# A change to a kernel

A Trainium2 kernel in raw Bass. Each change is traced through the code before it is run; then its result is given, and at the end why.

## The inputs

From the reference program:

~~~python
kernel_name = 'mk_conv_attn_hybrid_d2_conv_nchw128_r2_04ec46'
~~~

The reference program's inputs, by name, type and shape:

~~~text
x: float32 [8, 64, 32, 32]
L0_conv_offset_w: float32 [18, 64, 3, 3]
L0_conv_offset_b: float32 [18]
L0_conv_weight: float32 [64, 64, 3, 3]
L0_conv_bias: float32 [64]
L1_attn_w_q: float32 [1024, 64]
L1_attn_w_k: float32 [1024, 64]
L1_attn_w_v: float32 [1024, 64]
L1_attn_w_o: float32 [64, 1024]
L1_ffn_sigma: float32 [16]
L1_ffn_phi: float32 [2048, 16]
L1_ffn_M_u: float32 [4, 3, 64, 64]
L1_ffn_M_phi_plus: float32 [4, 16, 64, 64]
L1_ffn_M_phi_minus: float32 [4, 16, 64, 64]
L1_ffn_log_weights: float32 [4]
L1_ffn_gumbel: float32 [4]
~~~

## The kernel

This version passes the check below. Parts that the changes do not touch are left out, as marked.

~~~python
from contextlib import ExitStack
import numpy as np
import concourse.bass as bass
from concourse import mybir
F32 = mybir.dt.float32
BF16 = mybir.dt.bfloat16
F32R = mybir.dt.float32r
I32 = mybir.dt.int32
ALU = mybir.AluOpType
ACT = mybir.ActivationFunctionType
AX = mybir.AxisListType
P = 128
B, C, H, W = 8, 64, 32, 32
S = H * W
G = B // 2
NT = S // P
# ... lines 17 to 21 left out
HEADS, E = 16, 64
# ... lines 23 to 37 left out
def wait_apart(eng, sem, value, apart):
    eng.wait_ge(sem, value)
    eng.sem_inc(apart, 1)
def open_memory(nc, ctx, stage):
    def sb(name, shape, dt=F32):
        return ctx.enter_context(nc.sbuf_tensor(f"{stage}_{name}", shape, dt))
# ... lines 44 to 48 left out
def offsets_stage(nc, m, d):
    with ExitStack() as ctx:
        sb, ps, sem = open_memory(nc, ctx, "offsets")
# ... lines 52 to 64 left out
        offS = sb("offS", [36, S])
# ... lines 66 to 81 left out
        s_dve = sem("dve")
        s_apart = sem("apart")
# ... lines 84 to 108 left out
        with nc.Block() as block:
            @block.sync
            def _(sp):
# ... lines 112 to 121 left out
                for corner in range(4):
                    shift = HP * (corner // 2) + corner % 2
                    for n, first in ((FRONT - shift, 0), (shift, FRONT - shift + B * PIX)):
# ... lines 125 to 127 left out
                with sp.Fori(0, G) as g:
                    sp.wait_ge(s_pixT, 3 * g + 3 + 3)
                    for corner in range(4):
                        shift = HP * (corner // 2) + corner % 2
                        rows = d.table[FRONT - shift:FRONT - shift + B * PIX].rearrange(
# ... lines 133 to 144 left out
            def _(dve):
                do = Chain(dve, s_dve)
# ... lines 147 to 159 left out
                do(dve.tensor_tensor(dev[:, :], dev[:, :], dev[:, :], ALU.mult))
# ... lines 161 to 166 left out
                do(dve.reciprocal(rstd[:, :], dev[:, :]))
                dve.wait_ge(s_const, 64)
                N = 11
                with dve.Fori(0, G) as g:
                    step = Chain(dve, s_dve, g * N + do.n)
                    dve.wait_ge(s_pixps, 3 * g + 3)
                    dve.tensor_scalar(xpad[:, 1:H + 1, 1:W + 1], m.X[:, g, :].rearrange("p (h w) -> p h w", h=H),
                                      mean[:, bass.ds(g, 1)], rstd[:, bass.ds(g, 1)], ALU.subtract,
                                      ALU.mult).then_inc(s_xpad, 1)
# ... lines 176 to 189 left out
                    step(dve.tensor_scalar(near_, far_, -1.0, 1.0, ALU.mult, ALU.add))
                    for cy, wy in ((0, near), (1, far)):
                        for cx, wx in ((0, near), (1, far)):
                            ins = dve.tensor_tensor(
                                m.Wc[:, g, :, :, :, 2 * cy + cx].rearrange("p t b k -> p (t b k)"),
                                wy[:, :, :, :, 0].rearrange("p t b k -> p (t b k)"),
                                wx[:, :, :, :, 1].rearrange("p t b k -> p (t b k)"), ALU.mult)
                    step(ins)
                    step(dve.scalar_tensor_tensor(
                        out=idxf[:, g, :, :, :].rearrange("p t b k -> p (t b k)"),
                        in0=fl[:, :, :, :, 0].rearrange("p t b k -> p (t b k)"), scalar=float(HP),
                        in1=fl[:, :, :, :, 1].rearrange("p t b k -> p (t b k)"), op0=ALU.mult, op1=ALU.add))
                    assert step.n == N
                do = Chain(dve, s_dve, G * N + do.n)
# ... lines 204 to 207 left out
            def _(pe):
# ... lines 209 to 214 left out
                with pe.Fori(0, G) as g:
# ... lines 216 to 234 left out
                    wait_apart(pe, s_offread, g + 1, s_apart)
# ... lines 236 to 239 left out
            def _(act):
# ... lines 241 to 243 left out
                with act.Fori(0, G) as g:
# ... lines 245 to 248 left out
                    for k, w, n in ((0, 4, P), (1, 4, P), (2, 1, P), (2, 1, PIX - (NCH - 1) * P)):
# ... lines 250 to 254 left out
                        ins = act.activation(pixT[0:n, first:first + w, :].rearrange("p a b -> p (a b)"),
                                             psP[0:n, k, (first % 4) * P:(first % 4 + w) * P], ACT.Copy)
                        if k < 2 or n < P:
                            ins.then_inc(s_pixT, 1)
def deform_stage(nc, m, d):
    with ExitStack() as ctx:
        sb, ps, sem = open_memory(nc, ctx, "deform")
# ... lines 262 to 299 left out
        s_dve = sem("dve")
        s_apart = sem("apart")
# ... lines 302 to 323 left out
        with nc.Block() as block:
# ... lines 325 to 347 left out
            def _(pool):
                with pool.Fori(0, G * NT) as it:
                    for r in range(2):
                        wait_apart(pool, s_gfree[r], it + 1, s_apart)
                        pool.tensor_copy(idx[:, r, :], m.IDX[:, it, r, :]).then_inc(s_idx, 1)
                        wait_apart(pool, s_idx, 2 * it + r + 1, s_apart)
# ... lines 354 to 359 left out
            def _(dve):
# ... lines 361 to 365 left out
                with dve.Fori(0, G) as g:
                    with dve.Fori(0, NT) as t:
                        for r in range(2):
                            it = g * NT + t
                            step = Chain(dve, s_dve, it * N + 2 * r)
                            dve.wait_ge(s_gath[r], 16 * K2 * it + 16 * K2)
                            v = gat[:, r, :, :, :].rearrange("p k q c -> p (k q) c")
                            w = m.Wc[:, g, t, r, :, :].rearrange("p k q -> p (k q)").unsqueeze(2).to_broadcast([P, 4 * K2, C])
                            step(dve.tensor_tensor(v, v, w, ALU.mult))
# ... lines 375 to 382 left out
                        step = Chain(dve, s_dve, it * N + 4)
# ... lines 384 to 387 left out
                        dve.sem_inc(s_apart, 1)
# ... lines 389 to 394 left out
                        step(dve.reciprocal(rstd[:, :], std[:, :]))
                        for r in range(2):
                            ins = dve.tensor_scalar(xn[:, r, :], m.T[:, 2 * g + (r + 1), t, :], mv[:, r, 0:1], rstd[:, r:r + 1],
                                                    ALU.subtract, ALU.mult)
# ... lines 399 to 409 left out
            def _(pe):
                pe.wait_ge(s_w, 48)
                with pe.Fori(0, G * NT) as it:
# ... lines 413 to 416 left out
                        for k in range(5):
                            w = P if k < 4 else C
                            ins = pe.transpose(psT[0:w, r, k // 4, (k % 4) * P:(k % 4) * P + P],
                                               smp[:, r, k * P:k * P + w], m.ident[:, :])
                        ins.then_inc(s_smpT, 1)
                        pe.wait_ge(s_evac, n + 3)
                        pe.wait_ge(s_xs, it + 1)
                        pe.wait_ge(s_out, n + 1)
                        for k in range(5):
                            w = P if k < 4 else C + 1
                            pe.matmul(psR[:, r, 0:C], smpT[0:w, r, k, :], convw[0:w, k, :], start=(k == 0), stop=False)
                        pe.matmul(psR[:, r, 0:C], xs[:, :], m.ident[:, C * r:C * r + C], start=False,
                                  stop=True).then_inc(s_res, 1)
                    wait_apart(pe, s_xn, it + 1, s_apart)
                    for r in range(2):
                        ins = pe.transpose(psX[0:C, r, :], xn[:, r, :], m.ident[:, :])
                    ins.then_inc(s_xnT, 1)
            @block.scalar
            def _(act):
                with act.Fori(0, G) as g:
                    with act.Fori(0, NT) as t:
                        it = g * NT + t
                        act.wait_ge(s_res, 2 * it + 2)
                        act.activation(xs[:, :], m.X[:, g, bass.ds(t * P, P)], ACT.Copy).then_inc(s_xs, 1)
                        for r in range(2):
                            n = it * 2 + r
                            act.wait_ge(s_smpT, n + 3)
                            act.wait_ge(s_res, n + 1)
                            act.activation(smpT[:, r, 0:4, :].rearrange("p k n -> p (k n)"), psT[:, r, 0, :], ACT.Copy)
                            act.activation(smpT[0:C, r, 4, :], psT[0:C, r, 1, 0:P], ACT.Copy).then_inc(s_evac, 1)
                        for r in range(2):
                            n = it * 2 + r
                            act.wait_ge(s_res, n + 3)
                            act.activation(m.T[:, g * 2 + (r + 1), t, :], psR[:, r, 0:C], ACT.Copy).then_inc(s_out, 1)
                        act.wait_ge(s_var, it + 1)
                        act.activation(std[:, :], var[:, :], ACT.Sqrt).then_inc(s_std, 1)
                        act.wait_ge(s_xnT, it + 1)
                        act.wait_ge(s_st, 16 * it + 16)
                        act.activation(xT[0:C, :, :], psX[0:C, :, :], ACT.Copy).then_inc(s_xh, 1)
STEPS = [(0,), (7, 6), (4, 5), (3,), (1,), (2,)]
NS = len(STEPS)
ROPE_OF = ((0, 0), (1, 0), (1, 1), (0, 1))
K_AT, Q_AT = (0, 3), (1, 2)
MAX_OF = {"a": [(0, 0, 1)], "b": [(1, 0, 2)], "c": [(2, 0, 3)], "d": [(3, 0, 4)],
          "e": [(4, 0, 4)], "f": [(5, 0, 4)], "g": [(6, 0, 4)], "h": [(7, 0, 4)],
          "i": [(5, 4, 2)], "j": [(4, 4, 1), (6, 4, 3)], "k": [(7, 4, 4)]}
UNITS = {
    0: [[("rope", 0), ("rope", 1)],
        [("rope", 2), ("rope", 3)],
        [],
        [("max", "d")],
        [("max", "a")],
        [("max", "b"), ("max", "g"), ("max", "f"), ("out",), ("max", "e")]],
    1: [[("max", "c")],
        [("max", "i"), ("max", "h")],
        [("max", "j"), ("max", "k")],
        [("out",), ("row",)],
        [],
        []],
}
def uppers_of(name):
    i, k0, _ = MAX_OF[name][-1]
    return max(K_AT[k0 // 4], Q_AT[i // 4])
PAIR_MAX = [u for half in range(2) for units in UNITS[half] for u in units if u[0] == "max"]
FIRST_USE = {next(u for u in PAIR_MAX if uppers_of(u[1]) >= r): r
             for r in sorted({uppers_of(u[1]) for u in PAIR_MAX})}
def half_steps(half):
    steps = [j for j, tiles in enumerate(STEPS) if any(t // 4 == half for t in tiles)]
    return steps[0], steps[-1]
HALF_STEPS = [half_steps(half) for half in range(2)]
POOL_ORDER = [("add", 0), ("add", 1), ("lower", 0), ("add", 2), ("lower", 1), ("add", 3), ("lower", 2), ("lower", 3), ("token", 0), ("token", 1)]
BODY_HEADS = 4
UPPER_AT = {1: [0, 1], 3: [2], 5: [3]}
SLOTS = 3
PV_LAG = 2
KQ_COPIES = 16 * (2 * 6 + 2 * 4)
PV_AT = {(0, "end"): -2, (1, "after"): -1, (2, "after"): 0, (3, "after"): 1, (4, "end"): 2, (5, "after"): 3}
LEAVE_AT = 1
ORDER = [(h, j, u) for h in range(BODY_HEADS) for j in range(NS) for u in [("S", j)] + UNITS[h % 2][j]]
AHEAD = [(2, NS - 1, ("rope", r)) for r in range(4)] + \
# ... lines 497 to 503 stand in the diff
ACT_BODY, DVE_BODY = reads_before(ORDER, N_BODY, True), reads_before(ORDER, N_BODY, False)
def columns(step):
    tiles = STEPS[step]
    if len(tiles) == 1:
        width = S - P * tiles[0]
        lead = HB - width // 2 if width > HB else 0
        return lead, [(tiles[0], P * tiles[0], lead, lead + width)]
    if tiles[0] > tiles[1]:
        return P, [(tiles[0], S - 2 * P, 0, 2 * P), (tiles[1], P * tiles[1], 2 * P, 2 * P + S - P * tiles[1])]
    first = S - P * tiles[0]
    return 0, [(tiles[0], P * tiles[0], 0, first), (tiles[1], P * tiles[1], first, first + S - P * tiles[1])]
def by_bank(first, end):
    return [(max(first, c), min(end, c + HB)) for c in range(0, S, HB) if max(first, c) < min(end, c + HB)]
def widths(step):
    return sum(S - P * j for j in STEPS[step])
def place(head, unit):
    return [(h, u) for h, _, u in ORDER].index((head, unit))
def places(kind):
    return [i for i, (_, _, u) in enumerate(ORDER) if u[0] == kind]
def attention_stage(nc, m, d):
    NIT = B * HEADS // BODY_HEADS
    CB = HEADS // BODY_HEADS
    poff, pstep, ptot = {}, [], 0
    for tiles in STEPS:
        if tiles[0] % 4 == 3:
            ptot += P
        pstep.append(ptot)
        for j in tiles:
            poff[j] = ptot
            ptot += S - P * j
    with ExitStack() as ctx:
        sb, ps, sem = open_memory(nc, ctx, "attention")
        xb = sb("xb", [P, 2, S], F32R)
        wt = sb("wt", [P, 2, 2, 4, P], F32R)
        xt = sb("xt", [P, NT, P], F32R)
        wo = sb("wo", [P, HEADS, E + 1])
        cosT = sb("cosT", [P, S])
        sinT = sb("sinT", [P, S])
        KA = sb("KA", [P, 4, S], F32R)
        QA = sb("QA", [P, 4, S], F32R)
        KB = sb("KB", [P, 4, S], F32R)
        QB = sb("QB", [P, 4, S], F32R)
        tA = sb("tA", [P, 2, HB])
        tB = sb("tB", [P, 2, HB])
        qk = sb("qk", [P, 2, HB])
        nat_h = sb("nat_h", [P, 4, HB], F32R)
        nat_l = sb("nat_l", [P, 4, HB], F32R)
        probs = sb("probs", [P, 2, S])
        probs_h = sb("probs_h", [P, ptot], F32R)
        probs_l = sb("probs_l", [P, ptot], F32R)
        yT = sb("yT", [P, 2, S])
        scaled = sb("scaled", [P, 2, NT, C])
# ... lines 556 to 562 stand in the diff
        wvd = yT[0:C, :, :].rearrange("p a (h n) -> p (a h) n", n=P)
        wv = tA[0:C, :, :].rearrange("p a (h n) -> p (a h) n", n=C)
        wod = tB[0:C, :, :].rearrange("p a (h n) -> p (a h) n", n=C)
        pss = ps("pss", [P, SLOTS, S])
        psY = ps("psY", [P, S])
        s_const = sem("const")
        s_init = sem("init")
        s_zero = sem("zero")
        s_ones = sem("ones")
        s_apart = sem("apart")
        s_in = [sem("in0"), sem("in1")]
        s_full = sem("full")
        s_act = sem("act")
        s_dve = sem("dve")
        s_wv = sem("wv")
        s_diff = sem("diff")
        s_wvo = sem("wvo")
        s_xt = [sem("xt0"), sem("xt1")]
        s_pv = sem("pv")
        s_lo = sem("lo")
        s_sum = sem("sum")
        s_H = sem("H")
        s_mx = sem("mx")
        s_row = sem("row")
        s_dup = sem("dup")
        s_low = sem("low")
        s_ql = sem("ql")
        s_rec = sem("rec")
        s_T = sem("T")
        s_y = sem("y")
        with nc.Block() as block:
            @block.sync
            def _(sp):
                sp.dma_start(wv[:, :, :], d.wv).then_inc(s_wv, 16)
                sp.dma_start(wod[:, :, :], d.wo).then_inc(s_wv, 16)
                sp.dma_start(cosT[:, :], d.cos).then_inc(s_const, 16)
                sp.dma_start(sinT[:, :], d.sin).then_inc(s_const, 16)
                sp.dma_start(mask_f[:, :, :], d.masks).then_inc(s_const, 16)
                sp.wait_ge(s_wv, 32)
                sp.wait_ge(s_const, 48)
            @block.tensor
            def _(pe):
                pe.wait_ge(s_diff, 3)
                for h in range(HEADS):
                    ins = pe.matmul(pss[:, 0, C * h:C * h + C], wvd[:, h, :], wod[:, h, :], start=True, stop=True)
                ins.then_inc(s_wvo, 1)
            @block.scalar
            def _(act):
                act.wait_ge(s_init, 2)
                act.wait_ge(s_wvo, 1)
                act.activation(wo[:, :, 0:E], pss[:, 0, :].rearrange("p (h e) -> p h e", h=HEADS), ACT.Copy).then_inc(s_wvo, 1)
            @block.gpsimd
            def _(pool):
                pool.memset(wo[:, :, :], 0.0).then_inc(s_init, 1)
                pool.wait_ge(s_init, 1)
                pool.memset(wo[0:1, :, E:E + 1], 1.0).then_inc(s_init, 1)
                pool.memset(probs_l[:, :].bitcast(F32), 0.0).then_inc(s_ones, 1)
                pool.memset(probs_h[:, :].bitcast(F32), 1.0).then_inc(s_ones, 1)
                pool.wait_ge(s_ones, 2)
                for j in (3, 7):
                    pool.memset(probs_h[:, poff[j] - P:poff[j]].bitcast(F32), 0.0).then_inc(s_ones, 1)
            @block.vector
            def _(dve):
                dve.memset(wvd[:, :, :], 0.0).then_inc(s_diff, 1)
                dve.wait_ge(s_wv, 32)
                dve.wait_ge(s_diff, 1)
                for n in range(2):
                    dve.tensor_tensor(wvd[:, :, C * n + 1:C * n + C], wv[:, :, 1:C],
                                      wv[:, :, 0:1].to_broadcast([C, HEADS, C - 1]), ALU.subtract).then_inc(s_diff, 1)
                for t in (QB, KB):
                    dve.memset(t[E:P, 0:4:2, :].bitcast(F32), 0.0)
                    dve.memset(t[0:E, 1:4:2, :].bitcast(F32), 0.0).then_inc(s_zero, 1)
                dve.wait_ge(s_zero, 2)
                dve.memset(KB[E:E + 2, 0:4:2, :].bitcast(F32), 1.0)
                dve.memset(KB[0:2, 1:4:2, :].bitcast(F32), 1.0).then_inc(s_zero, 1)
                dve.tensor_copy(identb[:, :], m.ident[:, :]).then_inc(s_zero, 1)
                dve.wait_ge(s_const, 48)
                dve.tensor_copy(mask_b[:, :, :], mask_f[:, :, :]).then_inc(s_zero, 1)
                dve.sem_inc(s_lo, 2 + NS)
                dve.sem_inc(s_sum, 2)
                dve.sem_inc(s_H, 2)
                dve.sem_inc(s_T, 2)
        with nc.Block() as block:
            @block.sync
            def _(sp):
# ... lines 648 to 651 left out
                def copy(pp, r, done):
# ... lines 653 to 655 left out
                    for n in range(2):
                        rows, others = slice(E * n, E * n + E), slice(E * (1 - n), E * (1 - n) + E)
# ... lines 658 to 661 left out
                    for n in range(2):
                        rows, others = slice(E * n, E * n + E), slice(E * (1 - n), E * (1 - n) + E)
# ... lines 664 to 669 left out
                def row(pp, count):
                    wait_apart(sp, s_act, count, s_apart)
                    for n in range(2):
                        at = E * (1 - n)
# ... lines 674 to 683 left out
                sp.wait_ge(s_full, 4)
                load(0, 0, 2)
                row(0, ACT_AHEAD)
                rope1, rope0 = places("rope")[3::4]
                row1, row0 = [reads_before(ORDER, i + 1, True) for i in places("row")]
                free1, free0 = [reads_before(ORDER, [o[0] for o in ORDER].index(h), True) for h in (0, 2)]
                with sp.Fori(0, B) as b:
                    with sp.Fori(0, CB) as c:
                        it = b * CB + c
                        for pp, last_rope, free, last_row in ((1, rope1, free1, row1), (0, rope0, free0, row0)):
                            wait_apart(sp, s_act, it * ACT_BODY + (ACT_AHEAD + free), s_apart)
                            for r in range(4):
                                copy(pp, r, 8 * it + 4 * (2 - pp))
                            sp.wait_ge(s_full, it * N_BODY + (N_AHEAD + last_rope + 1))
                            cc = c + (2 - pp)
                            load(pp, (b + cc // CB) % B, (cc % CB) * 2 + pp)
                            row(pp, it * ACT_BODY + (ACT_AHEAD + last_row))
                    for half in range(2):
                        sp.wait_ge(s_pv, BODY_HEADS * NS * CB * b + (BODY_HEADS * NS * CB + HALF_STEPS[half][1] + 1))
                        tokens(half, (b + 1) % B)
                sp.wait_ge(s_in[0], 32 * NIT + 64)
                sp.wait_ge(s_in[1], 32 * NIT + 32)
                sp.wait_ge(s_dup, KQ_COPIES * (2 * NIT + 1))
                sp.wait_ge(s_ql, 64 * (2 * NIT + 1))
                sp.wait_ge(s_row, 32 * (2 * NIT + 1))
                for half in range(2):
                    sp.wait_ge(s_xt[half], 16 * B + 16)
            @block.tensor
            def _(pe):
                def unit(h, u, slot, it, head=None):
                    kind = u[0]
                    out = pss[:, slot, :]
                    k = h // 2
                    pp = 1 - k
                    if kind == "S":
# ... lines 719 to 731 left out
                    elif kind == "max":
# ... lines 733 to 735 left out
                        for i, k0, nk in MAX_OF[u[1]]:
                            q, kt = (i % 4) * P, (k0 % 4) * P
                            width = max(nk * P, 2 * P)
                            for n in range(2):
                                rows = slice(E * n, E * n + E)
# ... lines 741 to 744 left out
                            if k0 + nk == i + 1:
                                for a in range(2):
                                    for n in range(2):
                                        rows = slice(E * n, E * n + E)
# ... lines 749 to 751 left out
                    elif kind == "row":
# ... lines 753 to 762 left out
                    elif kind == "out":
                        project(out, (h - 1) % 2, BODY_HEADS * it + h + 1, head)
                        return
                    ins.then_inc(s_full, 1)
                def project(out, buffer, count, head):
                    pe.wait_ge(s_y, count)
                    for t in range(NT):
                        ins = pe.matmul(out[:, t * P:t * P + E + 1], yT[:, buffer, t * P:(t + 1) * P], wo[:, head, :],
                                        start=True, stop=True)
                    ins.then_inc(s_full, 1)
                keys = [kt_ for tiles in STEPS for kt_ in tiles]
                last_key = [kt_ for kt_ in keys if kt_ < 4][-1], keys[-1]
                def pv(it, h, j, b=None):
                    pe.wait_ge(s_lo, BODY_HEADS * NS * it + NS * h + j + 3 + NS)
                    if j == 0 and (h >= 0):
                        pe.wait_ge(s_y, BODY_HEADS * it + h + 1)
                    for half in range(2):
                        if h == 0 and j == HALF_STEPS[half][0]:
                            pe.wait_ge(s_xt[half], 16 * b + 16)
                    for kt_ in STEPS[j]:
                        q = poff[kt_] - P * kt_
                        for a, (cols, pr) in enumerate(((P, probs_h), (C, probs_l))):
                            for c0, c1 in by_bank(P * kt_, S):
                                c0 = min(c0, c1 - 2 * P)
                                ins = pe.matmul(psY[0:cols, c0:c1], xt[:, kt_, 0:cols], pr[:, q + c0:q + c1],
                                                start=(a == 0 and j == 0),
                                                stop=(a == 1 and kt_ == last_key[c1 // HB - 1]),
                                                skip_group_check=True)
                    ins.then_inc(s_pv, 1)
                def pv_due(it, n, place, b):
                    h, j, _ = ORDER[n]
                    if (j, place) in PV_AT:
                        step = PV_AT[j, place]
                        pv(it, h - (step < 0), step % NS, b)
                for n, (h, _, u) in enumerate(AHEAD):
                    if n >= SLOTS:
                        by_act = AHEAD[n - SLOTS][2][0] in BY_ACT
                        pe.wait_ge(s_act if by_act else s_dve, reads_before(AHEAD, n - SLOTS, by_act) + 1)
                    unit(h, u, n % SLOTS, -1)
                    if n == 3:
                        pe.wait_ge(s_xt[0], 16)
                        pe.wait_ge(s_xt[1], 16)
                        for j in range(NS - PV_LAG):
                            pv(0, -1, j)
                with pe.Fori(0, B) as b:
                    with pe.Fori(0, CB) as c:
                        it = b * CB + c
                        for n, (h, j, u) in enumerate(ORDER):
                            pv_due(it, n, "before" if u[0] == "S" else None, b)
                            if n >= SLOTS:
                                by_act = ORDER[n - SLOTS][2][0] in BY_ACT
                                count = reads_before(ORDER, n - SLOTS, by_act) + 1
                                pe.wait_ge(s_act if by_act else s_dve,
                                           it * (ACT_BODY if by_act else DVE_BODY) + ((ACT_AHEAD if by_act else DVE_AHEAD) + count))
                            elif n == 0:
                                pe.wait_ge(s_act, it * ACT_BODY + ACT_AHEAD)
                                pe.wait_ge(s_dve, it * DVE_BODY + DVE_AHEAD)
                            unit(h, u, (N_AHEAD + n) % SLOTS, it, (BODY_HEADS * c + HEADS - 1) % HEADS if h == 0 else BODY_HEADS * c + (h - 1))
                            pv_due(it, n, "after" if u[0] == "S" else None, b)
                            pv_due(it, n, "end" if n + 1 == N_BODY or ORDER[n + 1][2][0] == "S" else None, b)
                for j in range(NS - PV_LAG, NS):
                    pv(NIT, -1, j)
                pe.wait_ge(s_act, NIT * ACT_BODY + ACT_AHEAD)
                pe.wait_ge(s_dve, NIT * DVE_BODY + DVE_AHEAD)
                project(pss[:, 0, :], 1, BODY_HEADS * NIT + 1, HEADS - 1)
            @block.scalar
            def _(act):
                def leave(it, h):
                    act.wait_ge(s_pv, BODY_HEADS * NS * it + NS * h + 2 * NS)
                    act.activation(yT[:, h % 2, :], psY[:, :], ACT.Copy).then_inc(s_y, 1)
                def unit(h, u, slot, n, it):
                    if u[0] == "S":
                        j = u[1]
                        width = widths(j)
                        lead, _ = columns(j)
                        act.wait_ge(s_full, n + 1)
                        act.wait_ge(s_lo, BODY_HEADS * NS * it + NS * h + j + 1 + NS)
                        act.activation(probs[:, j % 2, 0:width], pss[:, slot, lead:lead + width], ACT.Exp,
                                       scale=float(E) ** -0.5)
                        act.wait_ge(s_pv, BODY_HEADS * NS * it + NS * h + j + 1)
                        act.activation(probs_h[:, pstep[j]:pstep[j] + width], pss[:, slot, lead:lead + width], ACT.Exp,
                                       scale=float(E) ** -0.5).then_inc(s_act, 1)
# ... lines 845 to 850 stand in the diff
                    act.wait_ge(s_sum, 4 * pair + r + 3)
                    act.activation(nat_h[:, r, :], qk[:, r % 2, :], ACT.Copy).then_inc(s_H, 1)
                for n, (h, _, u) in enumerate(AHEAD):
                    if n in (4, 5):
                        for r in (2 * (n - 4), 2 * (n - 4) + 1):
                            upper(r, 0)
                    unit(h, u, n % SLOTS, n, -1)
                with act.Fori(0, NIT) as it:
                    for n, (h, j, u) in enumerate(ORDER):
                        unit(h, u, (N_AHEAD + n) % SLOTS, it * N_BODY + (N_AHEAD + n), it)
                        if u[0] == "S" and j == LEAVE_AT:
                            leave(it, h - 1)
                        if h % 2 == 0 and ORDER[n + 1][2][0] == "S":
# ... lines 864 to 878 stand in the diff
                    if u[0] == "max":
                        first = 0
                        for i, k0, nk in MAX_OF[u[1]]:
                            scores = pss[:, slot, :].rearrange("p (n c) -> p n c", n=2)[:, :, first:first + nk * P]
                            ins = dve.tensor_reduce(mx_far[:, :, i - 4] if k0 else mx[:, :, i], scores, AX.X, ALU.max)
                            first += nk * P
                        ins.then_inc(s_dve, 1)
                        if u == PAIR_MAX[-1]:
                            dve.wait_ge(s_dve, seen)
                            dve.tensor_tensor(mx[:, :, NT // 2:NT], mx[:, :, NT // 2:NT], mx_far[:, :, :],
                                              ALU.max).then_inc(s_mx, 1)
                    if u[0] == "rope":
                        r = u[1]
                        c = ROPE_OF[r][1]
                        cols = slice(c * HB, (c + 1) * HB)
                        dve.wait_ge(s_sum, R + r + 1)
                        dve.tensor_tensor(tA[:, r % 2, :], pss[:, slot, 0:HB], cosT[:, cols], ALU.mult)
# ... lines 896 to 902 stand in the diff
                    with dve.Fori(0, CB) as c:
                        it = b * CB + c
                        for n, (h, j, u) in enumerate(ORDER):
                            unit(h, u, (N_AHEAD + n) % SLOTS, it * N_BODY + (N_AHEAD + n), 8 * it + (4 * (h // 2) + 4),
                                 it * DVE_BODY + (DVE_AHEAD + reads_before(ORDER, n + 1, False)), BODY_HEADS * it + h)
                            if n + 1 == N_BODY or ORDER[n + 1][2][0] == "S":
                                at = reads_before(ORDER, ORDER.index((h, j, ("S", j))), True) + 1
                                dve.wait_ge(s_act, it * ACT_BODY + (ACT_AHEAD + at))
# ... lines 911 to 918 stand in the diff
                    if not isinstance(pair, int) or 4 * pair + r > 1:
                        wait_apart(pool, s_low, 4 * pair + (r - 1), s_apart)
                    pool.wait_ge(s_dve, read)
                    pool.tensor_tensor(qk[:, r % 2, :], tA[:, r % 2, :], tB[:, r % 2, :], ALU.add).then_inc(s_sum, 1)
                def lower(r, pair):
                    if not isinstance(pair, int) or pair:
                        wait_apart(pool, s_ql if ROPE_OF[r][0] else s_dup, (64 if ROPE_OF[r][0] else KQ_COPIES) * pair, s_apart)
                    wait_apart(pool, s_sum, 4 * pair + r + 3, s_apart)
                    pool.wait_ge(s_H, 4 * pair + r + 3)
                    pool.tensor_tensor(nat_l[:, r, :], qk[:, r % 2, :], nat_h[:, r, :].bitcast(F32),
# ... lines 929 to 935 stand in the diff
                outs = places("out")
                for kind, r in POOL_ORDER:
                    if kind == "add":
                        add(r, r + 1, 0)
                    elif kind == "lower":
                        lower(r, 0)
                with pool.Fori(0, B) as b:
                    with pool.Fori(0, CB) as c:
                        it = b * CB + c
                        for k in range(2):
                            pair = 2 * it + (k + 1)
                            for kind, r in POOL_ORDER:
                                if kind == "add":
                                    add(r, it * DVE_BODY + (DVE_AHEAD + reads_before(ORDER, place(2 * k, ("rope", r)) + 1, False)), pair)
                                elif kind == "lower":
# ... lines 951 to 957 stand in the diff
LN_AT = 8
PHI = HB + 2 * P
def spectral_stage(nc, m, d):
    with ExitStack() as ctx:
        sb, ps, sem = open_memory(nc, ctx, "spectral")
        mix = sb("mix", [P, KF, NSC, 2, 2, C], F32R)
        mixu = sb("mixu", [P, 2, NSC, 3, P])
        sig = sb("sig", [P, KF])
        stats = sb("stats", [P, NT, 2, 6])
        mv = sb("mv", [P, NT, 2, 2])
        var = sb("var", [P, NT, 2])
        std = sb("std", [P, NT, 2])
        rstd = sb("rstd", [P, NT, 2])
        un = sb("un", [P, NT, 2, C])
        s_ln = sem("ln")
        s_var = sem("var")
        s_std = sem("std")
        s_un = sem("un")
        s_phi = sem("phi")
        s_small = sem("small")
        s_part = sem("part")
        s_cum = sem("cum")
        s_mh = sem("mh")
        s_w = sem("w")
        s_zero = sem("zero")
        s_dve = sem("dve")
        s_apart = sem("apart")
        s_sq = sem("sq")
        s_ex = sem("ex")
        def norm(dve, g, count):
            step = Chain(dve, s_ln, 4 * count)
            for t in range(NT):
                for b in range(2):
                    ins = dve.bn_stats(stats[:, t, b, :], m.T[:, 2 * g + (1 + b), t, :])
            step(ins)
            dve.sem_inc(s_apart, 1)
            for t in range(NT):
                for b in range(2):
                    ins = dve.bn_aggr(mv[:, t, b, :], stats[:, t, b, :])
            step(ins)
            step(dve.tensor_scalar(var[:, :, :], mv[:, :, :, 1], LN_EPS, None, ALU.add))
            dve.sem_inc(s_var, 1)
            dve.wait_ge(s_std, count + 1)
            step(dve.reciprocal(rstd[:, :, :], std[:, :, :]))
            for t in range(NT):
                for b in range(2):
                    ins = dve.tensor_scalar(un[:, t, b, :], m.T[:, 2 * g + (1 + b), t, :], mv[:, t, b, 0:1],
                                            rstd[:, t, b:b + 1], ALU.subtract, ALU.mult)
            ins.then_inc(s_un, 1)
        def std_of(act, count):
            act.wait_ge(s_var, count)
            act.activation(std[:, :, :], var[:, :, :], ACT.Sqrt).then_inc(s_std, 1)
        with ExitStack() as pre:
            sbp, _, _ = open_memory(nc, pre, "mixing")
            mp = sbp("mp", [P, NSC, KF, C])
            mm = sbp("mm", [P, NSC, KF, C])
            mu = sbp("mu", [P, NSC, 3, C])
            part = sbp("part", [P, 2, KF, C])
            cum = sbp("cum", [P, 2, KF, C])
            phif = sbp("phif", [P, KF * 2 * PHI // P])
            phis = sbp("phis", [P, 2, KF * 2 * PHI // P], F32R)
            cumu = sbp("cumu", [P, 3, C])
            lw = sbp("lw", [P, NSC])
            gum = sbp("gum", [P, NSC])
            top = sbp("top", [P, 2])
            soft = sbp("soft", [P, NSC])
            hard = sbp("hard", [P, NSC])
            eq = sbp("eq", [P, NSC])
            open_ = sbp("open_", [P, 1])
            w = sbp("w", [P, NSC])
            sig4 = sbp("sig4", [P, KF])
            with nc.Block() as block:
                @block.sync
                def _(sp):
                    sp.dma_start(lw[:, :], d.logw.partition_broadcast(P)).then_inc(s_small, 16)
                    sp.dma_start(gum[:, :], d.gumbel.partition_broadcast(P)).then_inc(s_small, 16)
                    sp.dma_start(sig[:, :], d.sigma.partition_broadcast(P)).then_inc(s_small, 16)
                    sp.dma_start(phif[:, :], d.phi.rearrange("k o n -> (k o n)").rearrange("(p n) -> p n", p=P)).then_inc(s_phi, 16)
                    for h in range(2):
                        rows = slice(C * h, C * h + C)
                        sp.dma_start(mp[rows], d.mpp).then_inc(s_w, 16)
                        sp.dma_start(mm[rows], d.mpm).then_inc(s_w, 16)
# ... lines 1040 to 1057 left out
                def _(act):
# ... lines 1059 to 1065 left out
                    for n in range(2 * NSC):
                        i, odd = divmod(n, 2)
                        act.wait_ge(s_cum, n + 1)
                        act.activation(mix[:, :, i, odd, 0, :], cum[:, odd], ACT.Copy).then_inc(s_mh, 1)
                @block.vector
                def _(dve):
                    do = Chain(dve, s_dve)
# ... lines 1073 to 1084 left out
                    do(dve.reciprocal(top[:, 1:2], top[:, 0:1]))
                    do(dve.tensor_scalar(soft[:, :], soft[:, :], top[:, 1:2], None, ALU.mult))
# ... lines 1087 to 1089 left out
                    for i in range(NSC):
                        do(dve.tensor_tensor(hard[:, i:i + 1], eq[:, i:i + 1], open_[:, :], ALU.mult))
# ... lines 1092 to 1101 left out
                    for n in range(2 * NSC):
                        i, odd = divmod(n, 2)
                        dve.wait_ge(s_part, n + 1)
                        if i:
                            dve.scalar_tensor_tensor(out=cum[:, odd], in0=part[:, odd], scalar=w[:, i:i + 1],
                                                     in1=cum[:, odd], op0=ALU.mult, op1=ALU.add).then_inc(s_cum, 1)
                        else:
                            dve.tensor_scalar(cum[:, odd], part[:, odd], w[:, 0:1], None, ALU.mult).then_inc(s_cum, 1)
                        if odd:
                            if i:
                                do(dve.scalar_tensor_tensor(out=cumu[:, :, :], in0=mu[:, i], scalar=w[:, i:i + 1],
                                                            in1=cumu[:, :, :], op0=ALU.mult, op1=ALU.add))
                            else:
                                do(dve.tensor_scalar(cumu[:, :, :], mu[:, i], w[:, 0:1], None, ALU.mult))
# ... lines 1116 to 1124 left out
        uT = sb("uT", [P, 2 + S])
# ... lines 1126 to 1139 left out
        s_full = sem("full")
# ... lines 1141 to 1150 left out
        with nc.Block() as block:
# ... lines 1152 to 1156 left out
            def _(dve):
                dve.memset(uT[:, 0:2], 0.0).then_inc(s_zero, 1)
                dve.sem_inc(s_full, 8)
# ... lines 1160 to 1163 left out
        with nc.Block() as block:
            @block.sync
            def _(sp):
                with sp.Fori(0, G) as g:
                    for k in range(KF):
                        sp.wait_ge(s_full, 64 * g + 4 * k + 4)
# ... lines 1170 to 1187 left out
            def _(pe):
                with pe.Fori(0, G) as g:
                    def conv(k):
                        pe.wait_ge(s_tz[k % 2], 64 * KF // 2 * g + 64 * (k // 2) + 64)
                        for e in range(4):
# ... lines 1193 to 1203 left out
                            ins.then_inc(s_full, 1)
# ... lines 1205 to 1253 left out
            def _(act):
                with act.Fori(0, G) as g:
                    act.wait_ge(s_uTps, g + 1)
                    act.activation(uT[:, 2:2 + S], psE[:, 0:2, :].rearrange("p a n -> p (a n)"), ACT.Copy).then_inc(s_uT, 1)
                    act.wait_ge(s_upps, g + 1)
                    act.activation(up[:, 0, :, :, :].rearrange("p a b n -> p (a b n)"),
                                   psE[:, 2:4, :].rearrange("p a n -> p (a n)"), ACT.Copy).then_inc(s_up, 1)
                    for k in range(KF):
                        act.wait_ge(s_mix, KF * g + k + 1)
                        for e in range(4):
                            act.wait_ge(s_full, 64 * g + 4 * k + e + 9)
                            for b in range(2):
                                rows = slice(C * b, C * b + C)
                                ins = act.activation(eo[rows, k % 2, e // 2, e % 2, b, :], psE[rows, e, :], ACT.Copy,
                                                     scale=sig[rows, k:k + 1])
# ... lines 1269 to 1272 left out
                    act.activation(low[:, :], acc[C:P, :], ACT.Copy).then_inc(s_low, 1)
            @block.vector
            def _(dve):
                with dve.Fori(0, G) as g:
# ... lines 1277 to 1281 left out
                    for k in range(KF):
                        for e in range(4):
                            dve.wait_ge(s_hi, 64 * g + 4 * k + e + 1)
                            for b in range(2):
                                rows, other = slice(C * b, C * b + C), slice(C * (1 - b), C * (1 - b) + C)
                                ins = dve.scalar_tensor_tensor(
                                    out=eo[other, k % 2, e // 2, e % 2, b, :], in0=psE[rows, e, :], scalar=sig[rows, k:k + 1],
                                    in1=eo[rows, k % 2, e // 2, e % 2, b, :].bitcast(F32), op0=ALU.mult, op1=ALU.subtract)
# ... lines 1290 to 1300 left out
def program(nc, a, out):
# ... lines 1302 to 1310 left out
    d.table = nc.dram_tensor("table", (FRONT + B * PIX, 4, C), F32).ap()
    d.xn = nc.dram_tensor("xn", (B, P, S), F32).ap()
    d.xt = nc.dram_tensor("xt", (B, P, NT, P), F32).ap()
# ... lines 1314 to 1316 left out
    with ExitStack() as ctx:
        sb, ps, sem = open_memory(nc, ctx, "kept")
        m.ident = sb("ident", [P, P])
        m.T = sb("T", [P, B + 1, NT, C])
        with ExitStack() as conv:
            sbc, _, _ = open_memory(nc, conv, "conv")
            m.X = sbc("X", [P, G, S])
# ... lines 1324 to 1329 left out
def constants():
# ... lines 1331 to 1339 left out
    angle = np.power(10000.0, 2.0 * np.arange(E // 2) / E).astype(f)
    theta = (np.arange(S, dtype=f)[:, None] * angle[None, :]).astype(np.float64)
    cos = np.cos(theta).astype(f).T
    sin = np.sin(theta).astype(f).T
    feat = np.arange(P) % E
# ... lines 1345 to 1352 left out
    for half in range(2):
        rows = np.arange(E * half, E * half + E)
# ... lines 1355 to 1360 left out
def layouts(i):
# ... lines 1362 to 1367 left out
    phi = i["L1_ffn_phi"][:S].reshape(HB, 2, KF).transpose(2, 1, 0)
    return dict(
# ... lines 1370 to 1375 left out
        wv=t(wv.reshape(HEADS, E, C).transpose(1, 0, 2)),
        wo=t(i["L1_attn_w_o"].T.reshape(HEADS, E, C).transpose(1, 0, 2)),
# ... lines 1378 to 1381 left out
def kernel(**inputs):
# ... lines 1383 to 1388 left out
    out = nc.dram_tensor("out", (B, C, H, W), F32, kind="ExternalOutput").ap()
# ... lines 1390 to 1392 left out
~~~

## The check

Each version is built for the chip and then run in the instruction-level simulator with its race detector on. The run must end, and the outputs must be finite and agree with the reference within bounds. A version can fail by a data race, a semaphore race, a deadlock, NaN or inf, wrong values, a read of memory that it has not written, or a refusal by the build. The simulator fills memory that was never written with NaN and refuses most reads of bytes that still belong to an earlier tile. The race detector takes semaphore waits and drains, with what follows from them, as order. Queue order serves between TensorE's matmuls and transposes, except in the row-tile case below; on another engine it does not order a compute instruction's write after an earlier compute instruction's read, whatever the distance. It also counts as data races, when nothing orders them, two engines on one PSUM bank and 32-partition quadrant, reads included; two matmuls from different row tiles of one tiling mode into one bank and quadrant; and two Pool instructions in which different Q7 cores both read or both write the same 16 partitions, the cores being counted from each operand's start partition. A wait on an engine's compute instruction covers its earlier compute instructions. Most reads of SBUF or PSUM bytes last written under another tensor's name are refused, padding included.

## Change 1, to the kernel above

~~~diff
--- before.py
+++ after.py
@@ -497,7 +497,7 @@
         [(3, NS - 1, u) for u in PAIR_MAX + [("row",)]]
 N_BODY, N_AHEAD = len(ORDER), len(AHEAD)
 assert N_BODY % SLOTS == 0
-BY_ACT = ("S", "row")
+BY_ACT = ("S", "row", "out")
 def reads_before(units, n, by_act):
     return sum((u[0] in BY_ACT) == by_act for _, _, u in units[:n])
 ACT_AHEAD, DVE_AHEAD = reads_before(AHEAD, N_AHEAD, True), reads_before(AHEAD, N_AHEAD, False)
@@ -556,7 +556,7 @@
         mx = sb("mx", [P, 2, NT])
         mx_far = sb("mx_far", [P, 2, NT // 2])
         rows_b = sb("rows_b", [2 * NT, P], F32R)
-        rec = sb("rec", [P, NT])
+        rec = sb("rec", [P, 2, NT])
         identb = sb("identb", [P, P], BF16)
         mask_f = qk[:, :, :].rearrange("p a n -> p (a n)")[:, 0:5 * P].rearrange("p (a n) -> p a n", n=P)
         mask_b = sb("mask_b", [P, 5, P], BF16)
@@ -845,6 +845,15 @@
                     if u[0] == "row":
                         act.wait_ge(s_full, n + 1)
                         act.activation(rows_b[:, :], pss[0:2 * NT, slot, 0:P], ACT.Copy, scale=-1.0).then_inc(s_act, 1)
+                    if u[0] == "out":
+                        scale_out(slot, h % 2, BODY_HEADS * it + h)
+                def scale_out(slot, buffer, before):
+                    out = pss[:, slot, :].rearrange("p (t c) -> p t c", t=NT)
+                    wait_apart(act, s_T, before + 1, s_apart)
+                    act.wait_ge(s_rec, before + 1)
+                    for t in range(NT):
+                        ins = act.activation(scaled[:, buffer, t, :], out[:, t, 0:E], ACT.Copy, scale=rec[:, buffer, t:t + 1])
+                    ins.then_inc(s_act, 1)
                 def upper(r, pair):
                     if not isinstance(pair, int) or pair:
                         wait_apart(act, s_dup, KQ_COPIES * pair, s_apart)
@@ -864,15 +873,14 @@
                             for r in UPPER_AT.get(j, []):
                                 upper(r, 2 * it + (h // 2 + 1))
                 leave(NIT, -1)
+                scale_out(0, 0, BODY_HEADS * NIT)
             @block.vector
             def _(dve):
-                def scale_out(slot, buffer, before):
+                def invert_sums(slot, n, buffer, before):
                     out = pss[:, slot, :].rearrange("p (t c) -> p t c", t=NT)
-                    dve.reciprocal(rec[:, :], out[:, :, E]).then_inc(s_rec, 1)
                     wait_apart(dve, s_T, before + 1, s_apart)
-                    dve.wait_ge(s_rec, before + 1)
-                    dve.tensor_tensor(scaled[:, buffer, :, :], out[:, :, 0:E],
-                                      rec[:, :].unsqueeze(2).to_broadcast([P, NT, E]), ALU.mult).then_inc(s_dve, 1)
+                    dve.wait_ge(s_full, n + 1)
+                    dve.reciprocal(rec[:, buffer, :], out[:, :, E]).then_inc(s_rec, 1)
                 def unit(h, u, slot, n, R, seen, before=None):
                     if u[0] not in BY_ACT:
                         dve.wait_ge(s_full, n + 1)
@@ -896,7 +904,7 @@
                         dve.tensor_tensor(tB[:, r % 2, :], pss[:, slot, HB:2 * HB], sinT[:, cols],
                                           ALU.mult).then_inc(s_dve, 1)
                     if u[0] == "out":
-                        scale_out(slot, h % 2, before)
+                        invert_sums(slot, n, h % 2, before)
                 for n, (h, _, u) in enumerate(AHEAD):
                     unit(h, u, n % SLOTS, n, 0, reads_before(AHEAD, n + 1, False))
                 with dve.Fori(0, B) as b:
@@ -911,8 +919,7 @@
                                 cols = slice(pstep[j], pstep[j] + widths(j))
                                 dve.tensor_tensor(probs_l[:, cols], probs[:, j % 2, 0:widths(j)],
                                                   probs_h[:, cols].bitcast(F32), ALU.subtract).then_inc(s_lo, 1)
-                dve.wait_ge(s_full, N_AHEAD + N_BODY * NIT + 1)
-                scale_out(0, 0, BODY_HEADS * NIT)
+                invert_sums(0, N_AHEAD + N_BODY * NIT, 0, BODY_HEADS * NIT)
             @block.gpsimd
             def _(pool):
                 def add(r, read, pair):
@@ -929,7 +936,7 @@
                                        ALU.subtract).then_inc(s_low, 1)
                 def add_out(read, buffer, image, before):
                     wait_apart(pool, s_T, before + 2, s_apart)
-                    wait_apart(pool, s_dve, read, s_apart)
+                    wait_apart(pool, s_act, read, s_apart)
                     t = m.T[:, image, :, :].rearrange("p t c -> p (t c)")
                     pool.tensor_tensor(t, t, scaled[:, buffer, :, :].rearrange("p t c -> p (t c)"),
                                        ALU.add).then_inc(s_T, 1)
@@ -951,7 +958,7 @@
                                     lower(r, pair)
                                 else:
                                     h = 2 * k + r
-                                    add_out(it * DVE_BODY + (DVE_AHEAD + reads_before(ORDER, outs[h], False) + 1), h % 2,
+                                    add_out(it * ACT_BODY + (ACT_AHEAD + reads_before(ORDER, outs[h], True) + 1), h % 2,
                                             b + (c + CB - 1) // CB if h == 0 else b + 1, BODY_HEADS * it + h)
                 add_out(NIT * DVE_BODY + (DVE_AHEAD + 1), 0, B, BODY_HEADS * NIT)
 SEGMENTS = [(0, 64, 3), (64, 128, 2), (128, 256, 1), (256, 512, 0)]
~~~

### Trace

1. The diff, hunk by hunk.
 - `BY_ACT` gains "out". Every count built with `reads_before` changes: `ACT_BODY`, `DVE_BODY`, and the waits on `s_act` and `s_dve`.
 - `rec` goes from `[P, NT]` to `[P, 2, NT]`, indexed by head parity.
 - ACT's `unit` gains an "out" branch and a new `scale_out`. It waits on `s_T` and `s_rec`, reads `pss` and `rec`, writes `scaled`, and increments `s_act`.
 - ACT's tail gains `scale_out(0, 0, BODY_HEADS * NIT)`.
 - DVE's `scale_out` becomes `invert_sums`, which waits on `s_T` and `s_full`, writes `rec` and increments `s_rec`. It no longer increments `s_dve`.
 - DVE's "out" branch and tail call `invert_sums`. The tail's separate `s_full` wait moves inside it.
 - Pool's `add_out` waits on `s_act` in place of `s_dve`.
 - The `add_out` call in the loop is recounted in `ACT_BODY`. The tail call `add_out(NIT * DVE_BODY + (DVE_AHEAD + 1), ...)` is context and is unaltered.

2. The constants. `STEPS` has 6 entries and `BODY_HEADS` is 4, so `ORDER` holds 24 "S" units. An even head adds 4 ropes, 6 max (d, a, b, g, f, e) and 1 out. An odd head adds 5 max (c, i, h, j, k), 1 out and 1 row. The body is 24 + 2·(11 + 7) = 60, a multiple of `SLOTS`. Under the new `BY_ACT`, ACT's share is 24 S + 2 row + 4 out = 30, and DVE's is 8 rope + 22 max = 30. Before the change they were 26 and 34. `AHEAD` is 4 ropes, 11 max and 1 row, which is 16 units: `ACT_AHEAD` = 1 and `DVE_AHEAD` = 15. `NIT` = 8·16/4 = 32.

3. Do the increments match the new counts? On DVE, "max" and "rope" still carry `then_inc(s_dve, 1)`, while `invert_sums` increments `s_rec` and not `s_dve`: 30 per body. On ACT, the S branch, the row branch and `scale_out` each increment `s_act` once: 30 per body. After the main loop `s_dve` = 15 + 32·30 = 975 and `s_act` = 1 + 960 = 961. The tensor queue's tail waits ask for exactly these two values, so they agree.

4. Is the slot of an "out" unit safe from reuse? The tensor queue waits on `s_act` when `ORDER[n - SLOTS][2][0] in BY_ACT`, and this now holds for "out". ACT's increment follows `act.wait_ge(s_rec, before + 1)`, which follows the DVE reciprocal. Thus both readers finish before the next matmul into those banks, and the two readers are apart from each other, as the Trainium skill's PSUM page demands for two engines in one bank and quadrant. No collision there.

5. Can ACT read `pss` before the projection is written? It has no `s_full` wait of its own in the "out" branch. DVE's `dve.wait_ge(s_full, n + 1)` comes before the reciprocal whose `s_rec` increment ACT awaits, so the order follows.

6. Is `rec[:, buffer]` overwritten while ACT reads it? For output m, DVE waits for `s_T` ≥ m + 1. The preset is 2 and the token addition for m raises it to m + 3, so additions through m − 2 are done. Addition m − 2 waited for ACT's `s_act` increment of output m − 2, the previous user of that half of `rec`. For m = 0 and 1 the preset suffices. The same wait on ACT guards `scaled` against Pool's read of output m − 2.

7. Are the operands legal? `scale=rec[:, buffer, t:t + 1]` is a `[P, 1]` fp32 SBUF operand, the per-partition pointer scale that the Trainium skill's ScalarE page allows. Each activation reads 64 columns of PSUM and writes 64 fp32 to SBUF. The eight write distinct `t`, and the increment on the last covers the earlier ones. `rec` grows by 32 bytes a partition.

8. Does the main loop cycle? In even head step 5, ACT runs S, then `scale_out`, then `upper(3)`. `scale_out` needs DVE's reciprocal, which follows DVE's difference for step 4, itself waiting on an earlier S activation. It also needs the token addition two back, which stands in Pool's previous pair, ahead of the current `lower` units that need `upper`. In odd head step 3 the addition needed is again from the previous pair. DVE's own `at` count includes "out" through `reads_before`. No ring forms in the printed lines.

9. Pool's loop call for the first trip: output 0 waits for `s_act` ≥ 0 + 1 + `reads_before(ORDER, outs[0], True)` + 1. Before that out stand 6 S units, so the value is 8. ACT's counter is 1 after `AHEAD`, 7 after six S and 8 after `scale_out`. For the last trip, it = 31, output 3: 29 ACT units precede within the body less those after it. The out of head 3 is followed by row, S 4 and S 5, so 26 precede it, giving 930 + 1 + 26 + 1 = 958. ACT reaches 958 exactly there.

10. Pool's tail call. `add_out(NIT * DVE_BODY + (DVE_AHEAD + 1), 0, B, BODY_HEADS * NIT)` computes 32·30 + 15 + 1 = 976. Inside, the line is now `wait_apart(pool, s_act, read, s_apart)`, so Pool waits for `s_act` ≥ 976. Does ACT ever get there? After 961 the tail runs `leave(NIT, -1)`, which increments `s_y`, then one `scale_out`, giving 962. `upper` increments `s_H`. ACT's program in this block is printed in full and has no other increment of `s_act`.

11. Could an unseen increment supply the missing 14? Extra counts from another queue would upset the exact `s_act` waits of steps 3 and 9. The value is short by `DVE_AHEAD` − `ACT_AHEAD` = 14, because the bodies are equal at 30. Pool therefore waits at its last addition for ever.

12. Do the tail's other engines get that far? The tensor queue has 961 and 975, and `s_y` rises by `leave`. The projection raises `s_full` to 16 + 1920 + 1 = 1937, which is what `invert_sums` awaits with n = 1936. DVE also needs `s_T` ≥ 129, met by addition 126. ACT then ends at `s_act` = 962. Only Pool is left, and the block cannot close.

13. Weighing. The loop's handoffs close in the printed lines, with no race or refusal found. The tail count, still in DVE units while the semaphore is ACT's, is certain on every schedule: 976 awaited, 962 reached. The forecast is a hang at the end of the attention stage.

Verdict before the run: it deadlocks (chance of passing: 3 in 100).

### Result

The version deadlocked.

~~~text
DeadlockException: Deadlock detected!
simulate(): machine quiescent with 5 timeline(s) still parked — deadlock:
  The program has branches, so an instruction said to be still to come may never run.
  Core 0: PL is stuck at I-3192 (EventSemaphore, just before kernel.py:941): attention_act (Sem156) is 962 and must be >= 976. Everything found on this core that adds to it has run; ACT I-2577 (Activation, kernel.py:855) is the last in program order.
  Core 0: PE is stuck at I-3202 (EventSemaphore, just after kernel.py:770): barrier_Pool_Activation_PE_DVE_SP_release (Sem97) is 0 and must be >= 1. PL I-3209 (EventSemaphore, just before kernel.py:1056) would add 4, but comes 5 instructions after I-3192, where PL is stuck; 3 more instructions would add to it.
  Core 0: ACT is stuck at I-3200 (EventSemaphore, just before kernel.py:1016): barrier_Pool_Activation_PE_DVE_SP_release (Sem97) is 0 and must be >= 1. PL I-3209 (EventSemaphore, just before kernel.py:1056) would add 4, but comes 5 instructions after I-3192, where PL is stuck; 3 more instructions would add to it.
  Core 0: SP is stuck at I-3206 (EventSemaphore, just before kernel.py:1039): barrier_Pool_Activation_PE_DVE_SP_release (Sem97) is 0 and must be >= 1. PL I-3209 (EventSemaphore, just before kernel.py:1056) would add 4, but comes 5 instructions after I-3192, where PL is stuck; 3 more instructions would add to it.
  ... the rest is left out
~~~

## Trying a fix

Steps 10 and 11 found this fault. The message has PL waiting for attention_act to be >= 976 while it is 962; the value is `NIT * DVE_BODY + (DVE_AHEAD + 1)`, which must be counted with `ACT_BODY` and `ACT_AHEAD`. The listing is cut after the SP line.

~~~diff
--- before.py
+++ after.py
@@ -961,5 +961,5 @@
                                     add_out(it * ACT_BODY + (ACT_AHEAD + reads_before(ORDER, outs[h], True) + 1), h % 2,
                                             b + (c + CB - 1) // CB if h == 0 else b + 1, BODY_HEADS * it + h)
-                add_out(NIT * DVE_BODY + (DVE_AHEAD + 1), 0, B, BODY_HEADS * NIT)
+                add_out(NIT * ACT_BODY + (ACT_AHEAD + 1), 0, B, BODY_HEADS * NIT)
 SEGMENTS = [(0, 64, 3), (64, 128, 2), (128, 256, 1), (256, 512, 0)]
 LN_AT = 8
~~~

The tail wait becomes 32·30 + 1 + 1 = 962, the value the message shows already reached, and that increment comes from the last `scale_out`, so `scaled` is complete when Pool reads it. The patch adds no wait and no space. What remains is a fault that the hang hid: one behind Pool's last wait, or a left-out line that still counts an "out" unit on `s_dve`. The loop already ran to its end, which makes the latter unlikely. Chance of passing: 88 in 100.

The patched version passed the check.

The run confirms the forecast: with the last addition waiting for 962 the block closes and the outputs agree, and no race in ACT's reads of `pss` or `rec` appeared; the patched version was not run on a chip. The patch cures the fault, adds no further order and gives up no part of the change. The printed `add_out` call in the loop already counts with `ACT_BODY`, and the pass shows that no other place needs mending for the check.

## Why change 1 failed

The rule comes from the code: a count passed to a wait must be one that the increments of that same semaphore can reach.

In the kernel before the change the tail call fed a wait on `s_dve`. There `DVE_BODY` was 34, and 32·34 + 15 + 1 = 1104 was exactly what the vector queue reached after its own tail `scale_out`. A chip would hang too, since the Trainium skill's debugging page names unsatisfiable semaphore waits as a cause of hangs; not run on a chip.

The trace in hindsight. The forecast was right, and steps 10 and 11 decided it. Step 1 overstates: not every count built with `reads_before` changes: `ACT_AHEAD` and `DVE_AHEAD` stay 1 and 15, since `AHEAD` holds no "out". Recounted, the body of 60 units split 30 and 30, the tail values 961 and 975, the first and last loop waits 8 and 958, and `s_full` 1937 are all correct. The failing run settles step 11's doubt about an unseen increment, and bears out step 8, since Pool reached its tail call without the loop stopping. The patched version passed with that one line altered, which agrees with step 13's finding of no race or refusal in the printed lines.

To carry over. When a change moves a handoff from one engine's semaphore to another's, recompute every call that passes a count into that wait, including the call after the loop. Test the last awaited value against the total that the new engine's increments reach.
